# A change to a kernel

A Trainium2 kernel in Tile for eight cores. Each change is traced through the code before it is run; then its result is given, and at the end why.

## The inputs

From the reference program:

~~~python
kernel_name = 'mk_audio_tower_d1_tok_aud1d768_r4_2fd6ad'
~~~

The reference program's inputs, by name, type and shape, before any split over the cores:

~~~text
x: bfloat16 [64, 4000]
L0_tok_conv_w0: bfloat16 [128, 1, 10]
L0_tok_ln_g0: bfloat16 [128]
L0_tok_ln_b0: bfloat16 [128]
L0_tok_conv_w1: bfloat16 [128, 128, 3]
L0_tok_ln_g1: bfloat16 [128]
L0_tok_ln_b1: bfloat16 [128]
L0_tok_conv_w2: bfloat16 [128, 128, 3]
L0_tok_ln_g2: bfloat16 [128]
L0_tok_ln_b2: bfloat16 [128]
L0_tok_conv_w3: bfloat16 [128, 128, 3]
L0_tok_ln_g3: bfloat16 [128]
L0_tok_ln_b3: bfloat16 [128]
L0_tok_conv_w4: bfloat16 [128, 128, 3]
L0_tok_ln_g4: bfloat16 [128]
L0_tok_ln_b4: bfloat16 [128]
L0_tok_conv_w5: bfloat16 [128, 128, 2]
L0_tok_ln_g5: bfloat16 [128]
L0_tok_ln_b5: bfloat16 [128]
L0_tok_conv_w6: bfloat16 [128, 128, 2]
L0_tok_ln_g6: bfloat16 [128]
L0_tok_ln_b6: bfloat16 [128]
L0_tok_fln_g: bfloat16 [128]
L0_tok_fln_b: bfloat16 [128]
L0_tok_proj_w: bfloat16 [128, 192]
L0_tok_proj_b: bfloat16 [192]
L0_attn_Wq: bfloat16 [192, 192]
L0_attn_bq: bfloat16 [192]
L0_attn_Wk: bfloat16 [192, 192]
L0_attn_bk: bfloat16 [192]
L0_attn_Wv: bfloat16 [192, 192]
L0_attn_bv: bfloat16 [192]
L0_attn_Wo: bfloat16 [192, 192]
L0_attn_bo: bfloat16 [192]
L0_ffn_router_w: bfloat16 [192, 8]
L0_ffn_w_gate: bfloat16 [8, 192, 192]
L0_ffn_w_up: bfloat16 [8, 192, 192]
L0_ffn_w_down: bfloat16 [8, 192, 192]
L0_ffn_ws_gate: bfloat16 [192, 768]
L0_ffn_ws_up: bfloat16 [192, 768]
L0_ffn_ws_down: bfloat16 [768, 192]
L0_ffn_sg_w: bfloat16 [192, 1]
L0_ffn_sg_b: bfloat16 [1]
~~~

## The kernel

This version passes the check below. Parts that the changes do not touch are left out, as marked.

~~~python
import numpy as np
import concourse.bass as bass
from concourse import mybir
F = mybir.dt.float32
H = mybir.dt.float16
B = mybir.dt.bfloat16
I32 = mybir.dt.int32
A = mybir.AluOpType
AF = mybir.ActivationFunctionType
AX = mybir.AxisListType
MAGIC = 1597463007.0
BIG = 30000.0
EPS = 1e-5
def input_shard_spec():
    return {"x": (("core_a", "core_b", "hbm"), None)}
def _consts():
# ... lines 17 to 20 left out
    hi = np.float32(np.float16(EPS * 1024.0))
    c[0, 512:516] = hi
    c[1, 512:516] = EPS * 1024.0 - hi
    r = np.sqrt(EPS * 128.0) * 1024.0
    hi = np.float32(np.float16(r))
    c[0, 516:520] = hi
    c[1, 516:520] = r - hi
    c[:, 520] = 1.0 / 128.0
    c[:, 521] = -1.0 / 128.0
    for n in range(96):
        c[32 * (n // 24) + n % 24, 928 + n] = 1.0
    for j in range(4):
        for u in range(2):
            c[97 + u, 544 + 32 * j + 16 + u] = 1.0
            c[99 + u, 672 + 32 * j + 16 + u] = 1.0
    t = np.arange(128) % 32
    u = np.where(t < 12, 0, 1)
    c[96, 800:928] = 1.0
    c[97, 800:928] = np.where(u != 0, -BIG, 0.0)
    c[98, 800:928] = np.where(u != 1, -BIG, 0.0)
# ... lines 41 to 46 stand in the diff
    V, S, P, G = nc.vector, nc.scalar, nc.tensor, nc.gpsimd
    def g(name):
        return ins["L0_" + name]
    def mk(ap, off, dims):
        return bass.AP(ap.tensor, ap.offset + off, [list(ap.ap[0])] + [list(d) for d in dims])
    with tc.sbuf_pool(name="w", bufs=1) as wp, tc.sbuf_pool(name="act", bufs=1) as ap_, tc.sbuf_pool(name="tmp", bufs=2) as tp:
        xt = wp.tile([128, 256], B, name="xt")
        x = ins["x"][:, :].flatten()
        cst = wp.tile([128, 1024], H, name="cst")
        ctab = nc.inline_tensor(_consts(), name="consts")
        w0 = wp.tile([128, 10], B, name="w0")
        gbr = wp.tile([16, 128], B, name="gbr")
        g0B = wp.tile([128, 128], B, name="g0B")
        b0r = wp.tile([1, 128], B, name="b0r")
        gB = {l: wp.tile([128, 128], B, name=f"gB{l}") for l in (4, 5, 6)}
# ... lines 62 to 74 stand in the diff
            nc.sync.dma_start(out=wr[l][:], in_=g(f"tok_conv_w{l}")[:, :, :].rearrange("o i k -> o (i k)"))
        for l in range(7):
            G.dma_start(out=gbr[l : l + 1, :], in_=g(f"tok_ln_g{l}")[:].unsqueeze(0))
            G.dma_start(out=gbr[8 + l : 9 + l, :], in_=g(f"tok_ln_b{l}")[:].unsqueeze(0))
        G.dma_start(out=gbr[7:8, :], in_=g("tok_fln_g")[:].unsqueeze(0))
        G.dma_start(out=gbr[15:16, :], in_=g("tok_fln_b")[:].unsqueeze(0))
        for l in (4, 5, 6):
            nc.sync.dma_start(out=gB[l][:], in_=g(f"tok_ln_g{l}")[:].unsqueeze(0).to_broadcast([128, 128]))
        idt = cst[:, 0:128]
        cen = cst[:, 128:256]
        k10 = cst[:, 384:512]
        epsr = cst[:, 512:516]
        epsq = cst[:, 516:520]
        pinv = cst[:, 520:521]
        pw = wp.tile([128, 192], B, name="pw")
        pbr = wp.tile([1, 192], B, name="pbr")
        nc.sync.dma_start(out=pw[:], in_=g("tok_proj_w")[:, :])
        nc.sync.dma_start(out=pbr[:], in_=g("tok_proj_b")[:].unsqueeze(0))
        wn = {}
        for n in ("q", "k", "v", "o"):
            wn[n] = wp.tile([96, 2, 192], B, name=f"wn{n}")
            nc.sync.dma_start(out=wn[n][:], in_=g(f"attn_W{n}")[:, :].rearrange("(c p) e -> p c e", p=96))
        wqk = {n: wp.tile([101, 2, 12, 32], B, name=f"w{n}T") for n in ("q", "k")}
        wvT = wp.tile([97, 2, 192], B, name="wvT")
        woT = wp.tile([128, 3, 192], B, name="woT")
        won = wp.tile([96, 2, 12, 32], B, name="won")
        bor = wp.tile([1, 192], B, name="bor")
        for n in ("q", "k"):
            G.memset(wqk[n][:], 0.0)
            nc.sync.dma_start(out=wqk[n][96:97, 0, :, 0:16], in_=g(f"attn_b{n}")[:].rearrange("(o h d) -> o h d", o=1, d=16))
        G.memset(won[:], 0.0)
        nc.sync.dma_start(out=wvT[96:97, 0, :], in_=g("attn_bv")[:].unsqueeze(0))
        nc.sync.dma_start(out=bor[:], in_=g("attn_bo")[:].unsqueeze(0))
        rw = wp.tile([97, 2, 9], B, name="rw")
        G.memset(rw[:], 0.0)
        nc.sync.dma_start(out=rw[0:96, :, 0:8], in_=g("ffn_router_w")[:, :].rearrange("(c p) e -> p c e", p=96))
        nc.sync.dma_start(out=rw[0:96, :, 8:9], in_=g("ffn_sg_w")[:, :].rearrange("(c p) e -> p c e", p=96))
        nc.sync.dma_start(out=rw[96:97, 0, 8:9], in_=g("ffn_sg_b")[:].unsqueeze(0))
        wgu = []
        for n in ("gate", "up"):
            t = wp.tile([96, 2, 2304], B, name=f"w{n}")
# ... lines 116 to 121 left out
            wgu.append(t)
        wd = wp.tile([128, 18, 192], B, name="wd")
        nc.sync.dma_start(out=wd[:, 0:12, :], in_=g("ffn_w_down")[:, :, :].rearrange("e h d -> (e h) d").rearrange("(m p) d -> p m d", p=128))
        nc.sync.dma_start(out=wd[:, 12:18, :], in_=g("ffn_ws_down")[:, :].rearrange("(m p) d -> p m d", p=128))
        mhalf = wp.tile([128, 8], F, name="mhalf")
        G.memset(mhalf[:], -0.5)
        h0 = [ap_.tile([128, 2, 800], H, name=f"h0_{b}") for b in range(4)]
        h1 = [ap_.tile([128, 2, 400], H, name=f"h1_{b}") for b in range(4)]
        h2 = [ap_.tile([128, 2, 200], H, name=f"h2_{b}") for b in range(4)]
        h3 = [ap_.tile([128, 2, 100], H, name=f"h3_{b}") for b in range(4)]
        h4 = [ap_.tile([128, 4, 50], H, name=f"h4_{b}") for b in range(2)]
        h5 = ap_.tile([128, 8, 24], H, name="h5")
        h6 = ap_.tile([128, 4, 32], H, name="h6")
        G.memset(h6[:], 0.0)
        for t in h3:
# ... lines 137 to 400 stand in the diff
            def sb(shape, dt, name):
                return ap_.tile(shape, dt, name=name)
            h6f = h6[:].rearrange("p c t -> p (c t)")
            sq6 = sb([128, 128], H, "sq6")
            V.tensor_tensor(sq6[:], h6f, h6f, A.mult)
            x1p = bank("a", bufs=2)
            P.matmul(x1p[:, 0:194], h6f, pP[:], start=True, stop=True)
            P.matmul(x1p[:, 256:257], k10, epsr[:, 0:1], start=True, stop=False, skip_group_check=True)
            P.matmul(x1p[:, 256:257], sq6[:], pinv, start=False, stop=True, skip_group_check=True)
            mst = sb([128, 3], F, "mst")
            V.tensor_copy(mst[:, 0:2], x1p[:, 192:194])
            vf = sb([128, 1], F, "vf")
            V.scalar_tensor_tensor(vf[:], mst[:, 0:1], mst[:, 1:2], x1p[:, 256:257], A.mult, A.add)
            rf = sb([128, 1], F, "rf")
            G.tensor_tensor(rf[:], vf[:], mhalf[:, 0:1], A.pow)
            x1 = sb([128, 192], F, "x1")
            V.scalar_tensor_tensor(x1[:], x1p[:, 0:192], rf[:], pbias[:], A.mult, A.add)
            def layernorm(xin, name):
# ... lines 419 to 422 left out
                ve = sb([128, 1], F, name + "ve")
                V.tensor_scalar(ve[:], mv[:, 1:2], EPS, None, A.add)
                r = sb([128, 1], F, name + "r")
                G.tensor_tensor(r[:], ve[:], mhalf[:, 0:1], A.pow)
                xn = sb([128, 192], H, name + "xn")
                V.tensor_scalar(xn[:], xin, mv[:, 0:1], r[:], A.subtract, A.mult)
# ... lines 429 to 431 left out
            G.dma_start(out=xnT[96:101, 0, :], in_=cst[96:101, 800:928])
            tps = bank("t", H)
            for ec in range(2):
                P.transpose(tps[0:96, 128 * ec : 128 * ec + 128], xn1[:, 96 * ec : 96 * ec + 96], idt)
            V.tensor_copy(xnT[0:96].rearrange("p c t -> p (c t)"), tps[0:96, 0:256])
            x1b = sb([128, 192], F, "x1b")
            G.tensor_tensor(x1b[:], x1[:], bob[:], A.add)
            qkT = {}
            for n in ("q", "k"):
                qp = bank("a", bufs=2)
                for i in range(3):
                    for ec in range(2):
                        K = 101 if ec == 0 else 96
                        P.matmul(
                            qp[:, 128 * i : 128 * i + 128],
                            wqk[n][0:K, ec, 4 * i : 4 * i + 4, :].rearrange("p h d -> p (h d)"),
                            xnT[0:K, ec, :],
                            start=(ec == 0),
                            stop=(ec == 1),
                        )
                t = sb([128, 3, 128], H, n + "T")
                if n == "q":
                    S.activation(t[:].rearrange("p i t -> p (i t)"), qp[:, 0:384], AF.Copy, scale=0.25)
# ... lines 455 to 457 left out
            vp = bank("a", bufs=2)
            P.matmul(vp[:, 0:192], xnT[0:97, 0, :], wvT[0:97, 0, :], start=True, stop=False)
            P.matmul(vp[:, 0:192], xnT[0:96, 1, :], wvT[0:96, 1, :], start=False, stop=True)
            vpad = sb([128, 12, 32], H, "vpad")
            G.memset(vpad[:], 0.0)
            S.activation(vpad[:, :, 0:16], vp[:, 0:192].rearrange("p (h d) -> p h d", d=16), AF.Copy)
            sp = ps.tile([128, 4, 512], F, name="sp", tag="s4")
# ... lines 465 to 477 left out
            V.tensor_reduce(mx[:], spv, AX.X, A.max)
            sd = sb([128, 4, 3, 24], F, "sd")
            V.tensor_tensor(sd[:].rearrange("p j i t -> p j (i t)").rearrange("p j (i t) -> p j i t", i=3), spv, mx[:].unsqueeze(3).to_broadcast([128, 4, 3, 24]), A.subtract)
            ex = sb([128, 12, 24], F, "ex")
            S.activation(ex[:].rearrange("p h t -> p (h t)"), sd[:].rearrange("p j i t -> p (j i t)"), AF.Exp)
            sm = sb([128, 12], F, "sm")
            V.tensor_reduce(sm[:], ex[:], AX.X, A.add)
# ... lines 485 to 487 left out
            G.memset(en[:], 0.0)
            V.tensor_tensor(en[:, :, 0:24], ex[:], rc[:].unsqueeze(2).to_broadcast([128, 12, 24]), A.mult)
# ... lines 490 to 515 left out
            tps = bank("t", H)
# ... lines 517 to 526 left out
            nb = sb([128, 1], F, "nb")
# ... lines 528 to 547 left out
            for lo, hi in pieces:
# ... lines 549 to 576 left out
                hz = tp.tile([128, 480], H, name="hz")
# ... lines 578 to 589 left out
            with tc.collective(replica_groups=[list(range(8))], shared_outs=[every[:]], sems=1) as cc:
                (recv,) = cc.sems
                cc.remote_dma_broadcast_einops(every[:], yo[:], remote_sem=recv, repeat="R p f -> S p R f")
                cc.wait_inc(recv, 16, acquire=[every[:]])
            nc.sync.dma_start(out=out[:, :, :].rearrange("(r b) s d -> (b s) r d", r=8), in_=every[:])
~~~

## The check

Each version is built for the chip and then run in the instruction-level simulator with its race detector on. The run must end, and the outputs must be finite and agree with the reference within bounds. A version can fail by a data race, a semaphore race, a deadlock, NaN or inf, wrong values, a read of memory that it has not written, or a refusal by the build. The simulator fills memory that was never written with NaN and refuses most reads of bytes that still belong to an earlier tile. Tile gives a tile its slot at its first write; tiles of one tag take their slots in the order in which the code first writes them, while other ready work may be reordered; a deadlock over slots is found when the kernel is built.

## Change 1, to the kernel above

~~~diff
--- before.py
+++ after.py
@@ -41,6 +41,76 @@
     c[99, 800:928] = u == 0
     c[100, 800:928] = u == 1
     return c.astype(np.float16)
+class _Buf:
+    def __init__(self, tag, make):
+        self.tag, self.make, self.ops, self.t = tag, make, [], None
+class _Sched:
+    def __init__(self, caps):
+        self.caps, self.ops = caps, []
+    TAIL = {"PE": 0.27, "ACT": 0.15, "DVE": 0.15, "POOL": 0.12, "SRC": 0.0}
+    def add(self, eng, hold, fn, deps=(), bufs=(), extra=0.0):
+        i = len(self.ops)
+        self.ops.append(dict(eng=eng, hold=hold, fn=fn, deps=[d for d in deps if d is not None], bufs=list(bufs), extra=extra))
+        for b in bufs:
+            b.ops.append(i)
+        return i
+    def run(self):
+        ops = self.ops
+        n = len(ops)
+        succ = [[] for _ in ops]
+        for i, o in enumerate(ops):
+            for d in o["deps"]:
+                succ[d].append(i)
+        prio = [0.0] * n
+        for i in reversed(range(n)):
+            o = ops[i]
+            prio[i] = o["hold"] + self.TAIL[o["eng"]] + o["extra"] + max((prio[j] for j in succ[i]), default=0.0)
+        done = [None] * n
+        free = {}
+        ring = {}
+        todo = set(range(n))
+        while todo:
+            best = None
+            cand = {}
+            for i in sorted(todo):
+                o = ops[i]
+                if any(done[d] is None for d in o["deps"]):
+                    continue
+                r = 0.0
+                for d in o["deps"]:
+                    lat = self.TAIL[ops[d]["eng"]]
+                    if ops[d]["eng"] == o["eng"] == "PE":
+                        lat = 0.0
+                    r = max(r, done[d] + lat)
+                ok = True
+                for b in o["bufs"]:
+                    if b.t is None:
+                        q = ring.setdefault(b.tag, [])
+                        if len(q) >= self.caps[b.tag]:
+                            old = q[len(q) - self.caps[b.tag]]
+                            if any(done[j] is None for j in old.ops):
+                                ok = False
+                                break
+                            r = max(r, max(done[j] + self.TAIL[ops[j]["eng"]] for j in old.ops))
+                if ok:
+                    cand.setdefault(o["eng"], []).append((r, i))
+            for e, l in cand.items():
+                t0 = max(free.get(e, 0.0), min(r for r, _ in l))
+                i = max((i for r, i in l if r <= t0 + 1e-9), key=lambda i: (prio[i], -i))
+                if best is None or t0 < best[0]:
+                    best = (t0, e, i)
+            t0, e, i = best
+            o = ops[i]
+            for b in o["bufs"]:
+                if b.t is None:
+                    ring.setdefault(b.tag, []).append(b)
+                    b.t = b.make()
+            if o["fn"] is not None:
+                o["fn"]()
+            done[i] = t0 + o["hold"]
+            free[e] = done[i] if e != "SRC" else 0.0
+            todo.discard(i)
+        return max(done)
 def kernel(tc, ins, outs):
     nc = tc.nc
     out = outs[0]
@@ -62,13 +132,12 @@
         ks = [10, 3, 3, 3, 3, 2, 2]
         wr = [None] + [wp.tile([128, 128 * ks[l]], B, name=f"wr{l}") for l in range(1, 7)]
         V.memset(xt[96:128, :], 0.0)
-        nc.sync.dma_start(out=xt[0:96, 0:255], in_=bass.AP(x.tensor, x.offset, [[250, 96], [1, 255]]))
+        S.dma_start(out=w0[:], in_=g("tok_conv_w0")[:, :, :].rearrange("o i k -> o (i k)"))
+        nc.sync.dma_start(out=xt[0:127, 0:255], in_=bass.AP(x.tensor, x.offset, [[250, 127], [1, 255]]))
         S.dma_start(out=cst[:, 0:256], in_=ctab[:, 0:256])
-        S.dma_start(out=w0[:], in_=g("tok_conv_w0")[:, :, :].rearrange("o i k -> o (i k)"))
-        nc.sync.dma_start(out=xt[96:127, 0:255], in_=bass.AP(x.tensor, x.offset + 96 * 250, [[250, 31], [1, 255]]))
-        G.dma_start(out=xt[127:128, 0:250], in_=bass.AP(x.tensor, x.offset + 31750, [[250, 1], [1, 250]]))
+        nc.sync.dma_start(out=xt[127:128, 0:250], in_=bass.AP(x.tensor, x.offset + 31750, [[250, 1], [1, 250]]))
+        G.dma_start(out=b0r[:], in_=g("tok_ln_b0")[:].unsqueeze(0))
         G.dma_start(out=g0B[:], in_=g("tok_ln_g0")[:].unsqueeze(0).to_broadcast([128, 128]))
-        G.dma_start(out=b0r[:], in_=g("tok_ln_b0")[:].unsqueeze(0))
         nc.sync.dma_start(out=wr[1][:], in_=g("tok_conv_w1")[:, :, :].rearrange("o i k -> o (i k)"))
         S.dma_start(out=cst[:, 384:1024], in_=ctab[:, 384:1024])
         for l in range(2, 7):
@@ -137,264 +206,394 @@
             G.memset(t[:, :, 99:100], 0.0)
         for t in h4:
             G.memset(t[:, :, 49:50], 0.0)
-        def halley(v, p, T, out_ap, pool_tag):
-            y0 = tp.tile([128, T], F, name="y0", tag=pool_tag + "y0")
-            a = tp.tile([128, T], F, name="ha", tag=pool_tag + "a")
-            w = tp.tile([128, T], F, name="hw", tag=pool_tag + "w")
-            z = tp.tile([128, T], F, name="hz", tag=pool_tag + "z")
-            V.tensor_scalar(y0[0:p].bitcast(I32), v.bitcast(I32), -0.5, MAGIC, A.mult, A.add)
-            V.tensor_tensor(a[0:p], v, y0[0:p], A.mult)
-            V.tensor_tensor(w[0:p], a[0:p], y0[0:p], A.mult)
-            V.scalar_tensor_tensor(z[0:p], w[0:p], -10.0 / 3.0, w[0:p], A.add, A.mult)
-            V.scalar_tensor_tensor(out_ap, z[0:p], 5.0, y0[0:p], A.add, A.mult)
+        MH = {}
         with tc.psum_pool(name="psA", bufs=1) as ps:
-            def bank(tag, dt=F, bufs=None):
-                bufs = bufs or {"c": 3, "bc": 2, "var": 2, "prep": 1}[tag]
-                return ps.tile([128, 512 if dt == F else 1024], dt, name=tag, tag=tag, bufs=bufs)
-            wz = wp.tile([128, 192], B, name="wz")
+            caps = {"c": 3, "bc": 2, "var": 2, "prep": 1}
+            sc = _Sched(caps)
+            add = sc.add
+            def buf(tag, dt=F):
+                return _Buf(tag, lambda: ps.tile([128, 512 if dt == F else 1024], dt, name=tag, tag=tag, bufs=caps[tag]))
+            def act_t(n, ptr=0, psum=True):
+                return ((61 if psum else 112) + n) / 1200.0 + 0.093 * ptr
+            def dve_t(n, rate=1.0, ptr=0):
+                return (62 + n / rate) / 960.0 + 0.06 * ptr
+            def pe_t(n, k=1, warm=True):
+                return k * max(0.03, n / (2400.0 if warm else 1200.0)) + 0.02
+            src = lambda t: add("SRC", t, None)
+            d_w0, d_x, d_c, d_b0, d_g0 = src(3.0), src(3.4), src(3.3), src(4.0), src(4.2)
+            d_wr = [None] + [src(4.2 + 0.4 * l) for l in range(1, 7)]
+            d_gb = src(12.0)
+            d_c2 = src(4.5)
+            d_tail = src(12.0)
+            d_qk = src(16.0)
+            def wt_(shape, dt, name):
+                return wp.tile(shape, dt, name=name)
+            wz, sel, xsT = wt_([128, 192], B, "wz"), wt_([1, 101], B, "sel"), wt_([101, 8, 16, 5], H, "xsT")
+            w0c, idb, bdg, xT = wt_([128, 10], H, "w0c"), wt_([128, 128], B, "idb"), wt_([55, 100], H, "bdg"), wt_([55, 640], B, "xT")
+            cenG, wpad = wt_([128, 128], H, "cenG"), wt_([101, 10, 128], H, "wpad")
+            prod, v0, v0e, r0 = wt_([128, 50, 10], F, "prod"), wt_([128, 50], F, "v0"), wt_([128, 50], F, "v0e"), wt_([128, 50], F, "r0")
+            y0, ha, hw, hz_ = (wt_([128, 50], F, f"hal{i}") for i in range(4))
+            xs = wt_([128, 50, 10], H, "xs")
             V.memset(wz[:], 0.0)
-            sel = wp.tile([1, 101], B, name="sel")
             V.memset(sel[:], 0.0)
             V.memset(sel[:, 100:101], 1.0)
-            xsT = wp.tile([101, 8, 16, 5], H, name="xsT")
             V.memset(xsT[96:101].rearrange("p a b c -> p (a b c)"), 1.0)
-            V.tensor_copy(wz[:, 90:100], w0[:])
-            c_w = bank("var")
-            P.matmul(c_w[:, 0:10], cen, w0[:], start=True, stop=True)
-            w0c = wp.tile([128, 10], H, name="w0c")
-            V.tensor_copy(w0c[:], c_w[:, 0:10])
-            xT_ps = bank("bc", B)
             xa = xt[:]
-            idb = wp.tile([128, 128], B, name="idb")
-            V.tensor_copy(idb[:], idt)
-            for gblk in range(5):
-                P.transpose(xT_ps[0:55, 128 * gblk : 128 * gblk + 128], xt[:, 50 * gblk : 50 * gblk + 55], idb[:])
-            gps = bank("var")
-            for j in range(10):
-                P.matmul(gps[0:55, 10 * j : 10 * j + 10], wz[:, 90 - 5 * j : 145 - 5 * j], w0c[:], start=True, stop=True)
-            bdg = wp.tile([55, 100], H, name="bdg")
-            V.tensor_scalar(bdg[:], gps[0:55, 0:100], 1.0 / 128.0, None, A.mult)
-            xT = wp.tile([55, 640], B, name="xT")
-            S.activation(xT[:], xT_ps[0:55, 0:640], AF.Copy)
-            gx = bank("bc")
-            for gblk in range(5):
-                P.matmul(
-                    gx[:, 100 * gblk : 100 * gblk + 100],
-                    xT[:, 128 * gblk : 128 * gblk + 128],
-                    bdg[:],
-                    start=True,
-                    stop=True,
-                )
-            cenG = wp.tile([128, 128], H, name="cenG")
-            V.scalar_tensor_tensor(cenG[:], g0B[:], 0.375, cen, A.mult, A.mult)
-            xwin = mk(xa, 0, [[5, 50], [1, 10]])
-            prod = wp.tile([128, 50, 10], F, name="prod")
-            V.tensor_tensor(prod[:], gx[:, 0:500].rearrange("p (t k) -> p t k", k=10), xwin, A.mult)
-            v0 = wp.tile([128, 50], F, name="v0")
-            V.tensor_reduce(v0[:], prod[:], AX.X, A.add)
-            v0e = wp.tile([128, 50], F, name="v0e")
-            V.tensor_scalar(v0e[:], v0[:], 0.0, EPS, A.max, A.add)
-            r0 = wp.tile([128, 50], F, name="r0")
-            halley(v0e[:], 128, 50, r0[:], "p")
-            xs = wp.tile([128, 50, 10], H, name="xs")
-            xsT_ps = bank("bc", H)
-            for ga, gb_ in ((0, 3), (3, 5)):
-                V.tensor_tensor(
-                    xs[:, 10 * ga : 10 * gb_, :],
-                    mk(xa, 50 * ga, [[5, 10 * (gb_ - ga)], [1, 10]]),
-                    r0[:, 10 * ga : 10 * gb_].unsqueeze(2).to_broadcast([128, 10 * (gb_ - ga), 10]),
-                    A.mult,
-                )
-                for gblk in range(ga, gb_):
-                    P.transpose(
-                        xsT_ps[0:100, 128 * gblk : 128 * gblk + 128],
-                        xs[:, 10 * gblk : 10 * gblk + 10, :].rearrange("p a b -> p (a b)"),
-                        idt,
-                    )
-                src = xsT_ps[0:100, 128 * ga : 128 * gb_].rearrange("p (g b i) -> p b i g", g=gb_ - ga, b=8)
-                if ga == 0:
-                    S.activation(xsT[0:100, :, :, ga:gb_], src, AF.Copy)
+            o_idb = add("DVE", 0.1, lambda: V.tensor_copy(idb[:], idt), [d_c])
+            bxT = buf("bc", B)
+            o_xt = []
+            for gb_ in range(5):
+                o_xt.append(
+                    add(
+                        "PE",
+                        0.11,
+                        lambda gb_=gb_: P.transpose(bxT.t[0:55, 128 * gb_ : 128 * gb_ + 128], xt[:, 50 * gb_ : 50 * gb_ + 55], idb[:]),
+                        [o_idb, d_x],
+                        [bxT],
+                    )
+                )
+            o_wz = add("DVE", 0.07, lambda: V.tensor_copy(wz[:, 90:100], w0[:]), [d_w0])
+            bcw = buf("var")
+            o_cw = add("PE", 0.05, lambda: P.matmul(bcw.t[:, 0:10], cen, w0[:], start=True, stop=True), [d_c, d_w0], [bcw])
+            o_w0c = add("DVE", 0.07, lambda: V.tensor_copy(w0c[:], bcw.t[:, 0:10]), [o_cw], [bcw])
+            bgp = buf("var")
+            def f():
+                for j in range(10):
+                    P.matmul(bgp.t[0:55, 10 * j : 10 * j + 10], wz[:, 90 - 5 * j : 145 - 5 * j], w0c[:], start=True, stop=True)
+            o_gp = add("PE", 0.5, f, [o_w0c, o_wz], [bgp])
+            o_bdg = add("DVE", 0.17, lambda: V.tensor_scalar(bdg[:], bgp.t[0:55, 0:100], 1.0 / 128.0, None, A.mult), [o_gp], [bgp])
+            halves = ((0, 3), (3, 5))
+            bgx = buf("bc")
+            bxs = buf("bc", H)
+            o_xsT = []
+            chain = []
+            for hi_, (ga, ge) in enumerate(halves):
+                n = ge - ga
+                T0, T1 = 10 * ga, 10 * ge
+                o_, i_ = (lambda ga=ga, ge=ge: xT[:, 128 * ga : 128 * ge]), (lambda ga=ga, ge=ge: bxT.t[0:55, 128 * ga : 128 * ge])
+                if hi_ == 0:
+                    o_c = add("ACT", act_t(128 * n), lambda o_=o_, i_=i_: S.activation(o_(), i_(), AF.Copy), o_xt[ga:ge], [bxT])
                 else:
-                    V.tensor_copy(xsT[0:100, :, :, ga:gb_], src)
-            wpad = wp.tile([101, 10, 128], H, name="wpad")
-            for lo, hi in ((0, 4), (4, 8), (8, 10)):
-                wpp = bank("c")
-                for j in range(lo, hi):
-                    o = wpp[0:101, 128 * (j - lo) : 128 * (j - lo) + 128]
-                    P.matmul(o, wz[:, 90 - 10 * j : 191 - 10 * j], cenG[:], start=True, stop=False)
-                    P.matmul(o, sel[:], b0r[:], start=False, stop=True)
-                S.activation(wpad[:, lo:hi, :].rearrange("p a b -> p (a b)"), wpp[0:101, 0 : 128 * (hi - lo)], AF.Copy)
-            gb_ps = bank("prep", B)
-            P.transpose(gb_ps[:, 0:16], gbr[:], idb[0:16, 0:16])
-            gb = wp.tile([128, 16], F, name="gb")
-            V.tensor_copy(gb[:], gb_ps[:, 0:16])
-            wt = [None]
+                    o_c = add("DVE", dve_t(128 * n), lambda o_=o_, i_=i_: V.tensor_copy(o_(), i_()), o_xt[ga:ge], [bxT])
+                og = []
+                for q in range(ga, ge):
+                    og.append(
+                        add(
+                            "PE",
+                            0.1,
+                            lambda q=q: P.matmul(bgx.t[:, 100 * q : 100 * q + 100], xT[:, 128 * q : 128 * q + 128], bdg[:], start=True, stop=True),
+                            [o_c, o_bdg],
+                            [bgx],
+                        )
+                    )
+                win_ = lambda T0=T0, T1=T1: mk(xa, 5 * T0, [[5, T1 - T0], [1, 10]])
+                o = add(
+                    "DVE",
+                    dve_t(100 * n),
+                    lambda T0=T0, T1=T1, win_=win_: V.tensor_tensor(
+                        prod[:, T0:T1], bgx.t[:, 10 * T0 : 10 * T1].rearrange("p (t k) -> p t k", k=10), win_(), A.mult
+                    ),
+                    og,
+                    [bgx],
+                )
+                o = add("DVE", dve_t(100 * n), lambda T0=T0, T1=T1: V.tensor_reduce(v0[:, T0:T1], prod[:, T0:T1], AX.X, A.add), [o])
+                sl = slice(T0, T1)
+                steps = [
+                    lambda sl=sl: V.tensor_scalar(v0e[:, sl], v0[:, sl], 0.0, EPS, A.max, A.add),
+                    lambda sl=sl: V.tensor_scalar(y0[:, sl].bitcast(I32), v0e[:, sl].bitcast(I32), -0.5, MAGIC, A.mult, A.add),
+                    lambda sl=sl: V.tensor_tensor(ha[:, sl], v0e[:, sl], y0[:, sl], A.mult),
+                    lambda sl=sl: V.tensor_tensor(hw[:, sl], ha[:, sl], y0[:, sl], A.mult),
+                    lambda sl=sl: V.scalar_tensor_tensor(hz_[:, sl], hw[:, sl], -10.0 / 3.0, hw[:, sl], A.add, A.mult),
+                    lambda sl=sl: V.scalar_tensor_tensor(r0[:, sl], hz_[:, sl], 5.0, y0[:, sl], A.add, A.mult),
+                ]
+                for fn in steps:
+                    o = add("DVE", dve_t(10 * n), fn, [o])
+                o = add(
+                    "DVE",
+                    dve_t(100 * n),
+                    lambda T0=T0, T1=T1, win_=win_: V.tensor_tensor(
+                        xs[:, T0:T1, :], win_(), r0[:, T0:T1].unsqueeze(2).to_broadcast([128, T1 - T0, 10]), A.mult
+                    ),
+                    [o],
+                )
+                def f(ga=ga, ge=ge):
+                    for q in range(ga, ge):
+                        P.transpose(
+                            bxs.t[0:100, 128 * q : 128 * q + 128],
+                            xs[:, 10 * q : 10 * q + 10, :].rearrange("p a b -> p (a b)"),
+                            idt,
+                        )
+                o = add("PE", 0.11 * n, f, [o], [bxs])
+                def f(ga=ga, ge=ge, hi_=hi_):
+                    i = bxs.t[0:100, 128 * ga : 128 * ge].rearrange("p (g b i) -> p b i g", g=ge - ga, b=8)
+                    if hi_ == 0:
+                        S.activation(xsT[0:100, :, :, ga:ge], i, AF.Copy)
+                    else:
+                        V.tensor_copy(xsT[0:100, :, :, ga:ge], i)
+                o_xsT.append(add("ACT" if hi_ == 0 else "DVE", act_t(128 * n) if hi_ == 0 else dve_t(128 * n), f, [o], [bxs]))
+            o_cG = add("DVE", 0.2, lambda: V.scalar_tensor_tensor(cenG[:], g0B[:], 0.375, cen, A.mult, A.mult), [d_g0, d_c])
+            o_wpad = []
+            for lo, hi in ((0, 3), (3, 6), (6, 9), (9, 10)):
+                bw = buf("c")
+                def f(lo=lo, hi=hi, bw=bw):
+                    for j in range(lo, hi):
+                        o = bw.t[0:101, 128 * (j - lo) : 128 * (j - lo) + 128]
+                        P.matmul(o, wz[:, 90 - 10 * j : 191 - 10 * j], cenG[:], start=True, stop=False)
+                        P.matmul(o, sel[:], b0r[:], start=False, stop=True)
+                o = add("PE", 0.21 * (hi - lo), f, [o_cG, o_wz, d_b0], [bw])
+                o_wpad.append(
+                    add(
+                        "ACT",
+                        act_t(128 * (hi - lo)),
+                        lambda lo=lo, hi=hi, bw=bw: S.activation(
+                            wpad[:, lo:hi, :].rearrange("p a b -> p (a b)"), bw.t[0:101, 0 : 128 * (hi - lo)], AF.Copy
+                        ),
+                        [o],
+                        [bw],
+                    )
+                )
+            gb = wt_([128, 16], F, "gb")
+            bgb = buf("prep", B)
+            o = add("PE", 0.05, lambda: P.transpose(bgb.t[:, 0:16], gbr[:], idb[0:16, 0:16]), [o_idb, d_gb], [bgb])
+            o_gb = add("DVE", 0.08, lambda: V.tensor_copy(gb[:], bgb.t[:, 0:16]), [o], [bgb])
+            wt = [None] + [wt_([128, ks[l], 128], H, f"wt{l}") for l in range(1, 7)]
+            o_wt = [None]
             for l in range(1, 7):
                 k = ks[l]
-                wps = bank("prep")
-                wv = wr[l][:].rearrange("o (i k) -> o k i", k=k)
-                for q in range(k):
-                    P.matmul(wps[:, 128 * q : 128 * q + 128], wv[:, q, :], cen, start=True, stop=True)
-                t = wp.tile([128, k, 128], H, name=f"wt{l}")
-                V.tensor_copy(t[:].rearrange("p a b -> p (a b)"), wps[:, 0 : 128 * k])
-                wt.append(t)
+                bw = buf("prep")
+                def f(l=l, k=k, bw=bw):
+                    wv = wr[l][:].rearrange("o (i k) -> o k i", k=k)
+                    for q in range(k):
+                        P.matmul(bw.t[:, 128 * q : 128 * q + 128], wv[:, q, :], cen, start=True, stop=True)
+                o = add("PE", 0.11 * k, f, [d_c, d_wr[l]], [bw])
+                o_wt.append(
+                    add(
+                        "DVE",
+                        dve_t(128 * k),
+                        lambda l=l, k=k, bw=bw: V.tensor_copy(wt[l][:].rearrange("p a b -> p (a b)"), bw.t[:, 0 : 128 * k]),
+                        [o],
+                        [bw],
+                    )
+                )
             def conv0(pr):
-                rhs = xsT[:, 2 * pr : 2 * pr + 2, :, :].rearrange("p b i g -> p (b i g)")
-                for lo, hi in ((0, 3), (3, 6), (6, 9), (9, 10)):
-                    c = bank("c")
-                    for j in range(lo, hi):
-                        P.matmul(c[:, 160 * (j - lo) : 160 * (j - lo) + 160], wpad[:, j, :], rhs, start=True, stop=True)
-                    o = h0[pr][:].rearrange("p b (m j) -> p j b m", j=10)[:, lo:hi]
-                    S.activation(
-                        o,
-                        c[:, 0 : 160 * (hi - lo)].rearrange("p (j b m) -> p j b m", b=2, m=80),
-                        AF.Gelu,
-                    )
-            def unit(l, N, rhs_of, out_ap, nb, Lq, dcopy=False):
+                outs_ = []
+                for gi, (lo, hi) in enumerate(((0, 3), (3, 6), (6, 9), (9, 10))):
+                    c = buf("c")
+                    n = hi - lo
+                    def f(lo=lo, hi=hi, c=c):
+                        rhs = xsT[:, 2 * pr : 2 * pr + 2, :, :].rearrange("p b i g -> p (b i g)")
+                        for j in range(lo, hi):
+                            P.matmul(c.t[:, 160 * (j - lo) : 160 * (j - lo) + 160], wpad[:, j, :], rhs, start=True, stop=True)
+                    o = add("PE", 0.09 * n, f, o_xsT + [o_wpad[gi]], [c])
+                    def f(lo=lo, hi=hi, c=c):
+                        S.activation(
+                            h0[pr][:].rearrange("p b (m j) -> p j b m", j=10)[:, lo:hi],
+                            c.t[:, 0 : 160 * (hi - lo)].rearrange("p (j b m) -> p j b m", b=2, m=80),
+                            AF.Gelu,
+                        )
+                    outs_.append(add("ACT", act_t(160 * n), f, [o], [c]))
+                return outs_
+            def unit(l, N, rhs_of, out_ap, nb, deps, dcopy=False):
                 k = ks[l]
-                c = bank("c")
-                for q in range(k):
-                    P.matmul(c[:, 0:N], wt[l][:, q, :], rhs_of(q), start=(q == 0), stop=(q == k - 1))
-                cs = tp.tile([128, N], H, name="cs", tag="cs", bufs=6)
-                sq = tp.tile([128, N], B, name="sq", tag="sq", bufs=4)
-                if dcopy:
-                    V.tensor_copy(cs[:], c[:, 0:N])
-                else:
-                    S.activation(cs[:], c[:, 0:N], AF.Copy)
-                V.tensor_tensor(sq[:], cs[:], cs[:], A.mult)
+                c, v, bc = buf("c"), buf("var"), buf("bc")
                 T = (N + 127) // 128
                 M = min(N, 128)
                 offs = [min(128 * i, N - M) for i in range(T)]
-                v = bank("var")
-                P.matmul(v[0:M, 0:T], k10[:, 0:M], epsr[:, 0:T], start=True, stop=False, skip_group_check=True)
-                for i, o in enumerate(offs):
-                    P.matmul(v[0:M, i : i + 1], sq[:, o : o + M], pinv, start=False, stop=True, skip_group_check=True)
-                rs = tp.tile([128, T], H, name="rs", tag="rs", bufs=6)
-                ve = tp.tile([128, T], F, name="ve", tag="ve", bufs=6)
-                V.tensor_copy(ve[0:M, :], v[0:M, 0:T])
-                G.tensor_tensor(rs[0:M, :], ve[0:M, :], mhalf[0:M, 0:T], A.pow)
-                bc = bank("bc")
-                for i, o in enumerate(offs):
-                    lo = 0 if i == 0 else 128 * i - o
-                    P.matmul(
-                        bc[:, o + lo : o + M],
-                        rs[0:M, i : i + 1].to_broadcast([M, 128]),
-                        idt[0:M, lo:M],
-                        start=True,
-                        stop=True,
-                    )
-                cn = tp.tile([128, N], H, name="cn", tag="cn", bufs=4)
-                V.scalar_tensor_tensor(cn[:], cs[:], gb[:, l : l + 1], bc[:, 0:N], A.mult, A.mult)
-                S.activation(out_ap, cn[:].rearrange("p (b n) -> p b n", b=nb), AF.Gelu, bias=gb[:, 8 + l : 9 + l])
-            def punit(l, M, wins, out_ap, in_dims):
+                cs, cn = ap_.tile([128, N], H, name="cs"), ap_.tile([128, N], H, name="cn")
+                sq = ap_.tile([128, N], B, name="sq")
+                rs, ve = ap_.tile([128, T], H, name="rs"), ap_.tile([128, T], F, name="ve")
+                def f():
+                    for q in range(k):
+                        P.matmul(c.t[:, 0:N], wt[l][:, q, :], rhs_of(q), start=(q == 0), stop=(q == k - 1))
+                o = add("PE", pe_t(N, k), f, list(deps) + [o_wt[l]], [c])
+                if dcopy:
+                    o_cs = add("DVE", dve_t(N), lambda: V.tensor_copy(cs[:], c.t[:, 0:N]), [o], [c])
+                else:
+                    o_cs = add("ACT", act_t(N), lambda: S.activation(cs[:], c.t[:, 0:N], AF.Copy), [o], [c])
+                o = add("DVE", dve_t(N, 2), lambda: V.tensor_tensor(sq[:], cs[:], cs[:], A.mult), [o_cs])
+                def f():
+                    P.matmul(v.t[0:M, 0:T], k10[:, 0:M], epsr[:, 0:T], start=True, stop=False, skip_group_check=True)
+                    for i, o in enumerate(offs):
+                        P.matmul(v.t[0:M, i : i + 1], sq[:, o : o + M], pinv, start=False, stop=True, skip_group_check=True)
+                o = add("PE", 0.03 * (T + 1), f, [o, d_c2], [v])
+                o = add("DVE", dve_t(T), lambda: V.tensor_copy(ve[0:M, :], v.t[0:M, 0:T]), [o], [v])
+                o = add("POOL", 0.36 + 0.16 * T, lambda: G.tensor_tensor(rs[0:M, :], ve[0:M, :], mhalf[0:M, 0:T], A.pow), [o])
+                def f():
+                    for i, o in enumerate(offs):
+                        lo = 0 if i == 0 else 128 * i - o
+                        P.matmul(
+                            bc.t[:, o + lo : o + M],
+                            rs[0:M, i : i + 1].to_broadcast([M, 128]),
+                            idt[0:M, lo:M],
+                            start=True,
+                            stop=True,
+                        )
+                o = add("PE", pe_t(128, T), f, [o], [bc])
+                o = add(
+                    "DVE",
+                    dve_t(N, 1, 1),
+                    lambda: V.scalar_tensor_tensor(cn[:], cs[:], gb[:, l : l + 1], bc.t[:, 0:N], A.mult, A.mult),
+                    [o, o_gb],
+                    [bc],
+                )
+                return add(
+                    "ACT",
+                    act_t(N, 1, False),
+                    lambda: S.activation(out_ap, cn[:].rearrange("p (b n) -> p b n", b=nb), AF.Gelu, bias=gb[:, 8 + l : 9 + l]),
+                    [o],
+                )
+            def punit(l, M, wins, out_ap, in_dims, deps):
                 k = ks[l]
                 T = len(wins)
-                c = bank("c")
-                P.matmul(
-                    c[0:M, :].rearrange("p (t n) -> p t n", n=256)[:, 0:T, 128:129],
-                    k10[:, 0:M],
-                    epsq[:, 0:T].unsqueeze(2),
-                    start=True,
-                    stop=False,
-                    skip_group_check=True,
-                )
+                c, z = buf("c"), buf("bc")
+                var, rs = ap_.tile([128, T], F, name="pv"), ap_.tile([128, T], F, name="prs")
+                jk, cs, dg = (ap_.tile([128, T, n_], d_, name=nm) for n_, d_, nm in ((129, B, "jk"), (128, H, "pcs"), (128, H, "dg")))
+                def f():
+                    P.matmul(
+                        c.t[0:M, :].rearrange("p (t n) -> p t n", n=256)[:, 0:T, 128:129],
+                        k10[:, 0:M],
+                        epsq[:, 0:T].unsqueeze(2),
+                        start=True,
+                        stop=False,
+                        skip_group_check=True,
+                    )
+                    for t in range(T):
+                        for q in range(k):
+                            P.matmul(
+                                c.t[0:M, 256 * t : 256 * t + 128],
+                                wins[t](q),
+                                wt[l][:, q, :],
+                                start=(q == 0),
+                                stop=(q == k - 1),
+                                skip_group_check=True,
+                            )
+                o_c = add("PE", pe_t(128, T * k, False), f, list(deps) + [o_wt[l], d_c2], [c])
+                o_v = [
+                    add(
+                        "ACT",
+                        act_t(129) + 0.19,
+                        lambda t=t: S.activation(
+                            jk[0:M, t, :], c.t[0:M, 256 * t : 256 * t + 129], AF.Square, scale=128.0**-0.5, accum_out=var[0:M, t : t + 1]
+                        ),
+                        [o_c],
+                        [c],
+                    )
+                    for t in range(T)
+                ]
+                o_cs = add(
+                    "DVE",
+                    dve_t(128 * T),
+                    lambda: V.tensor_tensor(
+                        cs[0:M],
+                        c.t[0:M, :].rearrange("p (t n) -> p t n", n=256)[:, 0:T, 0:128],
+                        gB[l][0:M].unsqueeze(1).to_broadcast([M, T, 128]),
+                        A.mult,
+                    ),
+                    [o_c],
+                    [c],
+                )
+                o_r = add("POOL", 0.36 + 0.16 * T, lambda: G.tensor_tensor(rs[0:M, :], var[0:M, :], mhalf[0:M, 0:T], A.pow), o_v)
+                def f():
+                    for t in range(T):
+                        P.matmul(z.t[:, 100 * t : 100 * t + M], gbr[:], idt[0:16, 8 + l : 9 + l].to_broadcast([16, M]), start=True, stop=False)
+                o_b = add("PE", pe_t(M, T), f, [d_gb, o_c], [z])
+                oz = []
                 for t in range(T):
-                    for q in range(k):
-                        P.matmul(c[0:M, 256 * t : 256 * t + 128], wins[t](q), wt[l][:, q, :], start=(q == 0), stop=(q == k - 1), skip_group_check=True)
-                var = tp.tile([128, T], F, name="pv", tag="pv", bufs=4)
-                jk = tp.tile([128, T, 129], B, name="jk", tag="jk", bufs=2)
-                for t in range(T):
-                    S.activation(jk[0:M, t, :], c[0:M, 256 * t : 256 * t + 129], AF.Square, scale=128.0**-0.5, accum_out=var[0:M, t : t + 1])
-                cs = tp.tile([128, T, 128], H, name="pcs", tag="pcs", bufs=4)
-                V.tensor_tensor(
-                    cs[0:M],
-                    c[0:M, :].rearrange("p (t n) -> p t n", n=256)[:, 0:T, 0:128],
-                    gB[l][0:M].unsqueeze(1).to_broadcast([M, T, 128]),
-                    A.mult,
-                )
-                rs = tp.tile([128, T], F, name="prs", tag="prs", bufs=4)
-                G.tensor_tensor(rs[0:M, :], var[0:M, :], mhalf[0:M, 0:T], A.pow)
-                z = bank("bc")
-                dg = tp.tile([128, T, 128], H, name="dg", tag="dg", bufs=4)
-                for t in range(T):
-                    zz = z[:, 100 * t : 100 * t + M]
-                    V.tensor_scalar(dg[0:M, t, 0:M], idt[0:M, 0:M], rs[0:M, t : t + 1], None, A.mult)
-                    P.matmul(zz, gbr[:], idt[0:16, 8 + l : 9 + l].to_broadcast([16, M]), start=True, stop=False)
-                    P.matmul(zz, cs[0:M, t, :], dg[0:M, t, 0:M], start=False, stop=True)
-                S.activation(out_ap, mk(z[:], 0, in_dims), AF.Gelu)
+                    o = add("DVE", 0.16, lambda t=t: V.tensor_scalar(dg[0:M, t, 0:M], idt[0:M, 0:M], rs[0:M, t : t + 1], None, A.mult), [o_r])
+                    oz.append(
+                        add(
+                            "PE",
+                            pe_t(M, 1, False),
+                            lambda t=t: P.matmul(z.t[:, 100 * t : 100 * t + M], cs[0:M, t, :], dg[0:M, t, 0:M], start=False, stop=True),
+                            [o, o_cs, o_b],
+                            [z],
+                        )
+                    )
+                return add("ACT", act_t(100 * T), lambda: S.activation(out_ap, mk(z.t[:], 0, in_dims), AF.Gelu), oz, [z])
             def taps(h, Lq):
                 return lambda q: h[:, :, q : q + 2 * Lq - 1 : 2]
             def win(flat, M):
                 return lambda q: flat[:, q : q + 2 * M - 1 : 2]
-            for pr in range(4):
-                conv0(pr)
+            o0 = [conv0(pr) for pr in range(4)]
+            o1, o2, o3, o4, o5 = {}, {}, {}, {}, {}
             for b in range(8):
                 pr, s = b // 2, b % 2
-                unit(1, 399, lambda q, pr=pr, s=s: h0[pr][:, s, q : q + 797 : 2], h1[pr][:, s : s + 1, 0:399], 1, 399, b in (3, 6))
+                o1[b] = unit(
+                    1, 399, lambda q, pr=pr, s=s: h0[pr][:, s, q : q + 797 : 2], h1[pr][:, s : s + 1, 0:399], 1, o0[pr], b in (3, 6)
+                )
             for pr in range(4):
-                unit(2, 398, taps(h1[pr], 199), h2[pr][:, :, 0:199], 2, 199)
+                o2[pr] = unit(2, 398, taps(h1[pr], 199), h2[pr][:, :, 0:199], 2, [o1[2 * pr], o1[2 * pr + 1]])
             for pr in range(4):
-                unit(3, 198, taps(h2[pr], 99), h3[pr][:, :, 0:99], 2, 99)
+                o3[pr] = unit(3, 198, taps(h2[pr], 99), h3[pr][:, :, 0:99], 2, [o2[pr]])
             for hf in range(2):
                 fl = [h3[2 * hf + t][:].rearrange("p s n -> p (s n)") for t in range(2)]
-                punit(4, 99, [win(f, 99) for f in fl], h4[hf][:, :, 0:49], [[50, 4], [1, 49]])
+                o4[hf] = punit(4, 99, [win(f, 99) for f in fl], h4[hf][:, :, 0:49], [[50, 4], [1, 49]], [o3[2 * hf], o3[2 * hf + 1]])
             for hf in range(2):
                 fl = h4[hf][:].rearrange("p s n -> p (s n)")
-                punit(5, 99, [win(fl, 99)], h5[:, 4 * hf : 4 * hf + 4, :], [[25, 4], [1, 24]])
-            punit(6, 96, [win(h5[:].rearrange("p s n -> p (s n)"), 96)], h6[:, :, 0:24], [[24, 4], [1, 24]])
-            gp = wp.tile([128, 192], H, name="gp")
-            V.tensor_scalar(gp[:], pw[:], gb[:, 7:8], None, A.mult)
-            pps = bank("prep")
-            P.matmul(pps[:, 0:192], cen, gp[:], start=True, stop=True)
-            pP = wp.tile([128, 194], H, name="pP")
-            V.tensor_copy(pP[:, 0:192], pps[:, 0:192])
-            V.tensor_copy(pP[:, 192:194], cst[:, 520:522])
-            fb = wp.tile([128, 1], B, name="fb")
-            V.tensor_copy(fb[:], gb[:, 15:16])
-            ones = cst[96:97, 800:928]
-            onesb = wp.tile([1, 128], B, name="onesb")
+                o5[hf] = punit(5, 99, [win(fl, 99)], h5[:, 4 * hf : 4 * hf + 4, :], [[25, 4], [1, 24]], [o4[hf]])
+            punit(6, 96, [win(h5[:].rearrange("p s n -> p (s n)"), 96)], h6[:, :, 0:24], [[24, 4], [1, 24]], [o5[0], o5[1]])
+            gp, pP, fb, onesb = wt_([128, 192], H, "gp"), wt_([128, 194], H, "pP"), wt_([128, 1], B, "fb"), wt_([1, 128], B, "onesb")
+            pbias, bob = wt_([128, 192], F, "pbias"), wt_([128, 192], F, "bob")
             V.memset(onesb[:], 1.0)
-            bps = bank("prep")
-            P.matmul(bps[:, 0:192], fb[:].to_broadcast([128, 128]), pw[:], start=True, stop=False)
-            P.matmul(bps[:, 0:192], onesb[:], pbr[:], start=False, stop=True)
-            P.matmul(bps[:, 256:448], onesb[:], bor[:], start=True, stop=True)
-            pbias = wp.tile([128, 192], F, name="pbias")
-            bob = wp.tile([128, 192], F, name="bob")
-            V.tensor_copy(pbias[:], bps[:, 0:192])
-            V.tensor_copy(bob[:], bps[:, 256:448])
+            o = add("DVE", 0.18, lambda: V.tensor_scalar(gp[:], pw[:], gb[:, 7:8], None, A.mult), [o_gb, d_tail])
+            bpp = buf("prep")
+            o = add("PE", 0.1, lambda: P.matmul(bpp.t[:, 0:192], cen, gp[:], start=True, stop=True), [o], [bpp])
+            add("DVE", 0.27, lambda: V.tensor_copy(pP[:, 0:192], bpp.t[:, 0:192]), [o], [bpp])
+            add("DVE", 0.07, lambda: V.tensor_copy(pP[:, 192:194], cst[:, 520:522]), [d_c2])
+            o = add("DVE", 0.07, lambda: V.tensor_copy(fb[:], gb[:, 15:16]), [o_gb])
+            bbp = buf("prep")
+            def f():
+                P.matmul(bbp.t[:, 0:192], fb[:].to_broadcast([128, 128]), pw[:], start=True, stop=False)
+                P.matmul(bbp.t[:, 0:192], onesb[:], pbr[:], start=False, stop=True)
+                P.matmul(bbp.t[:, 256:448], onesb[:], bor[:], start=True, stop=True)
+            o = add("PE", 0.3, f, [o, d_tail, d_qk], [bbp])
+            add("DVE", 0.27, lambda: V.tensor_copy(pbias[:], bbp.t[:, 0:192]), [o], [bbp])
+            add("DVE", 0.27, lambda: V.tensor_copy(bob[:], bbp.t[:, 256:448]), [o], [bbp])
             for n in ("q", "k", "v"):
-                tps = bank("prep", B)
-                tv = tps[0:96, 0:384].rearrange("p (c o) -> p c o", c=2)
+                bt = buf("prep", B)
+                def f(n=n, bt=bt):
+                    tv = bt.t[0:96, 0:384].rearrange("p (c o) -> p c o", c=2)
+                    for ec in range(2):
+                        for oc in range(2):
+                            P.transpose(tv[:, ec, 96 * oc : 96 * oc + 96], wn[n][:, oc, 96 * ec : 96 * ec + 96], idb[0:96, 0:96])
+                o = add("PE", 0.4, f, [d_tail, o_idb], [bt])
                 for ec in range(2):
-                    for oc in range(2):
-                        P.transpose(tv[:, ec, 96 * oc : 96 * oc + 96], wn[n][:, oc, 96 * ec : 96 * ec + 96], idb[0:96, 0:96])
-                if n == "v":
-                    V.tensor_copy(wvT[0:96], tv)
-                else:
-                    for ec in range(2):
-                        V.tensor_copy(wqk[n][0:96, ec, :, 0:16], tv[:, ec, :].rearrange("p (h d) -> p h d", d=16))
-                    V.tensor_copy(
-                        wqk[n][97:101, 0].rearrange("p h d -> p (h d)"),
-                        cst[97:101, 0:384],
-                    ) if False else None
+                    def f(n=n, bt=bt, ec=ec):
+                        tv = bt.t[0:96, 0:384].rearrange("p (c o) -> p c o", c=2)
+                        if n == "v":
+                            V.tensor_copy(wvT[0:96, ec], tv[:, ec])
+                        else:
+                            V.tensor_copy(wqk[n][0:96, ec, :, 0:16], tv[:, ec, :].rearrange("p (h d) -> p h d", d=16))
+                    add("DVE", 0.27, f, [o, d_qk], [bt])
             for n, o in (("q", 544), ("k", 672)):
                 for i in range(3):
-                    G.dma_start(
+                    nc.sync.dma_start(
+                        out=wqk[n][97:101, 0, 4 * i : 4 * i + 4, :].bitcast(H).rearrange("p h d -> p (h d)"),
+                        in_=ctab[97:101, o : o + 128],
+                    ) if False else G.dma_start(
                         out=wqk[n][97:101, 0, 4 * i : 4 * i + 4, :].rearrange("p h d -> p (h d)"),
                         in_=cst[97:101, o : o + 128],
                     )
-            for oc in range(2):
-                V.tensor_copy(won[:, oc, :, 0:16], wn["o"][:, oc, :].rearrange("p (h d) -> p h d", d=16))
-            wops = bank("prep", B)
-            wov = wops[:, 0:576].rearrange("p (i o) -> p i o", i=3)
+            o_won = [
+                add("DVE", 0.12, lambda oc=oc: V.tensor_copy(won[:, oc, :, 0:16], wn["o"][:, oc, :].rearrange("p (h d) -> p h d", d=16)), [d_qk])
+                for oc in range(2)
+            ]
+            bwo = buf("prep", B)
+            def f():
+                wov = bwo.t[:, 0:576].rearrange("p (i o) -> p i o", i=3)
+                for i in range(3):
+                    for oc in range(2):
+                        P.transpose(
+                            wov[:, i, 96 * oc : 96 * oc + 96],
+                            won[:, oc, 4 * i : 4 * i + 4, :].rearrange("p h d -> p (h d)"),
+                            idb[0:96, 0:96],
+                        )
+            o = add("PE", 0.6, f, o_won, [bwo])
             for i in range(3):
-                for oc in range(2):
-                    P.transpose(
-                        wov[:, i, 96 * oc : 96 * oc + 96],
-                        won[:, oc, 4 * i : 4 * i + 4, :].rearrange("p h d -> p (h d)"),
-                        idb[0:96, 0:96],
-                    )
-            V.tensor_copy(woT[:], wov)
+                add("DVE", 0.27, lambda i=i: V.tensor_copy(woT[:, i, :], bwo.t[:, 192 * i : 192 * i + 192]), [o], [bwo])
+            E_ = mybir.EngineType
+            with tc.manual_schedule(engines={E_.PE, E_.Activation, E_.DVE, E_.Pool}):
+                print("own schedule", sc.run())
         with tc.psum_pool(name="psB", bufs=1, reuse_waits="tile") as ps:
             def bank(tag, dt=F, bufs=1):
                 return ps.tile([128, 512 if dt == F else 1024], dt, name=tag, tag=tag, bufs=bufs)
~~~

### Trace

1. Hunks in order.
 (a) Adds `_Buf` and `_Sched`, a Python list scheduler with `caps` per PSUM tag.
 (b) Reorders input DMAs: `xt[0:127, 0:255]` is now one transfer, row 127 moves to `nc.sync`, and `w0` comes first on `S`.
 (c) Removes `halley`; the front end, `conv0`, `unit`, `punit` and the weight preparation become closures. PSUM tags are c 3, bc 2, var 2, prep 1. Temporaries of `unit` (`cs`, `cn`, `sq`, `rs`, `ve`) and `punit` (`pv`, `prs`, `jk`, `pcs`, `dg`) move from `tp` with `bufs=6/4/2` to `ap_`, which has `bufs=1`.
 (d) Inside `punit`, both bias matmuls are issued before both `cs` matmuls.
 (e) The closures are emitted by `sc.run()` inside `tc.manual_schedule(engines={PE, Activation, DVE, Pool})`.

2. Input DMAs. Row 126 reads 250·126 = 31500 up to 31755. Row 127 reads 31750 to 32000, the same last element as before. Columns 250 to 254 of row 127 come from `V.memset(xt[96:128, :], 0.0)`. The last transpose reads columns 200 to 254, and `mk(xa, 5 * T0, [[5, T1 - T0], [1, 10]])` ends at 5·49+9 = 254. All are written. The memset and the DMA overlap on rows 96 to 126, and Tile orders that WAW. Sound.

3. Can the scheduler emit a reader before its writer? Tile takes dependencies from emission order, so each closure needs a dep on its producer. `xT` halves need `o_xt[ga:ge]`; `gx` matmuls have `[o_c, o_bdg]`; `bdg` has `o_gp`, which has `o_w0c` and `o_wz`. `conv0` has `o_xsT + [o_wpad[gi]]`, with groups 0:3, 3:6, 6:9, 9:10 matching on both sides. `unit` has `o_wt[l]`, `o_gb` and the previous level: `taps(h1[pr], 199)` reads up to 2+396 = 398, covered by `[o1[2 * pr], o1[2 * pr + 1]]`. `punit(6)` has both `o5`. `gp` has `o_gb`; `fb` has `o_gb`; the `won` transposes have `o_won` but no `o_idb` dep. They read `idb`, yet `o_won` has only `d_qk` at 16.0, while `o_idb` is ready at 3.3, so it is emitted far earlier. No early read appears.

4. PSUM rings. `run` takes a new buffer only if every op of the buffer `caps` back is already placed: `if any(done[j] is None for j in old.ops): ok = False`. So each PSUM slot's previous tile is completely emitted before the next first write, for c, bc, var and prep alike. Lazy `b.make()` creates them in that order. PSUM slots cannot cycle.

5. SBUF slots: does the same protection cover `cs`? `bufs` of the closures holds only `_Buf` objects, `[c]`, `[v]`, `[bc]`. `cs, cn = ap_.tile([128, N], H, name="cs"), ap_.tile([128, N], H, name="cn")` is called once per `unit`, 8+4+4 = 16 times, always with the same name and no tag. The removed lines had `tag="cs", bufs=6`. Here the pool is `tc.sbuf_pool(name="act", bufs=1)`.
 Which tag does an untagged tile get? Elsewhere, `t = wp.tile([96, 2, 2304], B, name=f"w{n}")` makes two live tiles through one variable `t` in a one-buffer pool, so the given name, not the variable, must separate them. Equal names therefore share, as loop tiles do. All sixteen `cs` then have one slot; so do `cn`, `sq`, `rs`, `ve`.

6. Unit trips under the emitted order. Unit 0 on its engines: PE c0, ACT cs0, DVE sq0, PE v0, DVE ve0, POOL pow0, PE bc0, DVE cn0. N = 399, T = 4.
 Model times after cs0 ends: tail 0.15, sq0 0.27 plus 0.15, v0 0.15 plus 0.27, ve0 0.07 plus 0.15, pow0 0.36+0.64 = 1.0 plus 0.12, bc0 0.23 plus 0.27. cn0 becomes ready about 2.8 after cs0.
 Unit 1 depends on the same `o0[0]`, has equal priority and needs only a second c slot of three. ACT's cs1 takes (61+399)/1200 = 0.38. Convolution gelus rank above it, since units hang from them, so the convolutions tend to run first; afterwards c0, c1, c2 go back to back and cs0, cs1, cs2 follow at 0.38 steps.
 sq1 on DVE is therefore ready about 0.4 after sq0, while cn0 is ready more than 2 later. DVE order is sq0, sq1, ..., cn0.

7. Does that order close a cycle? The second `cs` tile gets its slot at its first write, ACT's cs1, which must wait for the last access of the first `cs` tile: cn0, `V.scalar_tensor_tensor(cn[:], cs[:], ...)`. cn0 stands on DVE behind sq1. sq1 reads the second `cs` tile, so it waits for cs1. cs1 → cn0 → sq1 → cs1. The Trainium skill's page on PSUM states that VectorE and ScalarE queues are strict FIFO, so cn0 cannot pass sq1. The cycle needs the emission order to be kept, which is what `manual_schedule` over DVE and Activation asks for by name; the builder's code is not printed. A middle trip (units 4 and 5) and the last (level 3) have the same shape: only one `cs` slot, and several units overlapped up to the `var` cap of two. With six slots before, the overlap fitted.

8. `punit` matmul order, T = 2 for l = 4. `o_b` issues `start=True, stop=False` into z columns 0:99 and then `start=True, stop=False` into columns 100:199 of the same bank. Then `cs` matmuls use `start=False`. The Trainium skill's page on PSUM says a first matmul clears the written bits of the whole 2 KiB bank on its quadrants, and that two groups open at once lose the first one's partial sum. So the second start clears columns 0:99, and the t = 0 product overwrites the bias instead of adding to it. Previously each t finished before the next started. For l = 5 and 6, T = 1 and this does not arise. On a chip it is a value fault if `tok_ln_b4` is not zero; the draw of that input is not printed. These two starts also lack `skip_group_check`, though what that check refuses is not printed.

9. Operand legality and the remaining places. `V.tensor_copy(xsT[0:100...])` reads PSUM as fp16, and reads may be any dtype. The pow on `G` reads `ve`/`var` in SBUF. `woT` copies are three slices of 192, together 576. The dead `if False` branch is not evaluated. `wvT[0:96, ec]` covers both ec. `prod` halves cover T 0:30 and 30:50. These hold.

10. Weighing. Two faults stand: the single `cs` slot, which the scheduler does not model, and the double start in z. The slot cycle is met when the kernel is built, before any value exists, so it ranks first. The z fault would follow if the slots were separate after all. The uncertainty is whether equal names share a slot and whether the manual order is held; both are the likelier reading. The forecast is a deadlock over slots.

Verdict before the run: it deadlocks (chance of passing: 15 in 100).

### Result

The version deadlocked.

~~~text
concourse.bass_interp.DeadlockException: Deadlock detected!
Tile cs_283 (needed by I-597, InstTensorCopy from kernel.py::410) is waiting for a slot of tag 'cs' (without tag= or offset=, a tile's tag is its name) of pool 'act' (bufs=1); all of that tag's slots are held by cs_268.
Tile c_604 (needed by I-605, InstMatmult from kernel.py::407) is waiting for a slot of tag 'c' (without tag= or offset=, a tile's tag is its name) of pool 'psA' (bufs=3); all of that tag's slots are held by c_587, c_593, c_598.
If the tiles on a line above must be live at the same time, raise bufs= for their tag or give some of them another tag.
Core 0, ins I-602, InstActivation from kernel.py::412 deadlocked waiting for instruction I-597, InstTensorCopy from kernel.py::410 to start in instruction I-602
Core 0, ins I-603, InstTensorTensor from kernel.py::413 deadlocked waiting for instruction I-597, InstTensorCopy from kernel.py::410 to start in instruction I-603
Core 0, ins I-606, InstMatmult from kernel.py::407 deadlocked waiting for instruction I-605, InstMatmult from kernel.py::407 to start in instruction I-606
Core 0, ins I-607, InstMatmult from kernel.py::407 deadlocked waiting for instruction I-606, InstMatmult from kernel.py::407 to start in instruction I-607
Core 0, ins I-608, InstTensorTensor from kernel.py::413 deadlocked waiting for instruction I-597, InstTensorCopy from kernel.py::410 to complete in instruction I-608
Core 0, ins I-608, InstTensorTensor from kernel.py::413 deadlocked waiting for instruction I-603, InstTensorTensor from kernel.py::413 to start in instruction I-608
Core 0, ins I-609, InstActivation from kernel.py::412 deadlocked waiting for instruction I-602, InstActivation from kernel.py::412 to start in instruction I-609
Core 0, ins I-610, InstTensorTensor from kernel.py::413 deadlocked waiting for instruction I-602, InstActivation from kernel.py::412 to complete in instruction I-610
[cut]
~~~

## Trying a fix

Steps 5 to 7 found it: tag 'cs' of pool 'act' has bufs=1. Tile ids step by five per `unit`, so cs_283 is likely b = 6, whose `dcopy` is I-597; cs_268 is then b = 3. Distinct tags in `unit` and `punit` cure it; step 8's overlapping z groups are mended too.

~~~diff
--- before.py
+++ after.py
@@ -400,7 +400,8 @@
                 M = min(N, 128)
                 offs = [min(128 * i, N - M) for i in range(T)]
-                cs, cn = ap_.tile([128, N], H, name="cs"), ap_.tile([128, N], H, name="cn")
-                sq = ap_.tile([128, N], B, name="sq")
-                rs, ve = ap_.tile([128, T], H, name="rs"), ap_.tile([128, T], F, name="ve")
+                u = len(sc.ops)
+                cs, cn = ap_.tile([128, N], H, name=f"cs{u}"), ap_.tile([128, N], H, name=f"cn{u}")
+                sq = ap_.tile([128, N], B, name=f"sq{u}")
+                rs, ve = ap_.tile([128, T], H, name=f"rs{u}"), ap_.tile([128, T], F, name=f"ve{u}")
                 def f():
                     for q in range(k):
@@ -447,6 +448,7 @@
                 T = len(wins)
                 c, z = buf("c"), buf("bc")
-                var, rs = ap_.tile([128, T], F, name="pv"), ap_.tile([128, T], F, name="prs")
-                jk, cs, dg = (ap_.tile([128, T, n_], d_, name=nm) for n_, d_, nm in ((129, B, "jk"), (128, H, "pcs"), (128, H, "dg")))
+                u = len(sc.ops)
+                var, rs = ap_.tile([128, T], F, name=f"pv{u}"), ap_.tile([128, T], F, name=f"prs{u}")
+                jk, cs, dg = (ap_.tile([128, T, n_], d_, name=f"{nm}{u}") for n_, d_, nm in ((129, B, "jk"), (128, H, "pcs"), (128, H, "dg")))
                 def f():
                     P.matmul(
@@ -494,10 +496,13 @@
                 )
                 o_r = add("POOL", 0.36 + 0.16 * T, lambda: G.tensor_tensor(rs[0:M, :], var[0:M, :], mhalf[0:M, 0:T], A.pow), o_v)
-                def f():
-                    for t in range(T):
-                        P.matmul(z.t[:, 100 * t : 100 * t + M], gbr[:], idt[0:16, 8 + l : 9 + l].to_broadcast([16, M]), start=True, stop=False)
-                o_b = add("PE", pe_t(M, T), f, [d_gb, o_c], [z])
                 oz = []
                 for t in range(T):
+                    o_b = add(
+                        "PE",
+                        pe_t(M),
+                        lambda t=t: P.matmul(z.t[:, 100 * t : 100 * t + M], gbr[:], idt[0:16, 8 + l : 9 + l].to_broadcast([16, M]), start=True, stop=False),
+                        [d_gb, o_c] + oz,
+                        [z],
+                    )
                     o = add("DVE", 0.16, lambda t=t: V.tensor_scalar(dg[0:M, t, 0:M], idt[0:M, 0:M], rs[0:M, t : t + 1], None, A.mult), [o_r])
                     oz.append(
~~~

Each call owns its temporaries, so no SBUF slot wait can point forward in the emitted order, and the PSUM caps are already modelled. The second z group starts only after the first product. The three wide tiles of sixteen units take about 33 KB per partition and the `punit` tiles about 6 KB; the printed tiles leave ample room. Left-out tail lines and an unseen fault in the manual schedule remain the risk. Chance of passing: 80 in 100.

The patched version passed the check.

The run confirms the patch as a whole; it was not run on a chip. It cures the slot cycle by giving each call's temporaries their own slots, and what it gives up is SBUF room: `cs`, `cn` and `sq` now take about 33 KB per partition in all, where one slot of each took about 2.4 KB. For l = 4 it also gives up issuing the second bias matmul before the first product. No run tested the `z` hunk alone, so step 8's fault is not proven.

## Why change 1 failed

The message states the rule that decides: a tile without `tag=` or `offset=` takes its name as its tag. Before the change, `tag="cs", bufs=6` gave six slots and Tile was free to reorder ready work. `_Sched.run` checks slots for `_Buf` objects only, so its order overlaps units as if `cs` had no limit, and `manual_schedule` keeps that order.

On a chip. The build stops while the instructions are being ordered, so no program exists and nothing reaches a chip.

The trace in hindsight. Steps 5 and 7 decided it: one name, one slot, and a read of the slot's holder placed behind a later unit's work on DVE. The message settles the first doubt of step 10, since equal names share, and the wait of I-603, on DVE like I-597, for I-597 to start bears out the second, that the order is held. Both had been inferences about the builder.

Step 7 is false in "gets its slot at its first write, ACT's cs1": the blocked write is a `V.tensor_copy` on DVE, so no ACT copy is needed to close the cycle. The order "sq0, sq1, ..., cn0" in step 6 leaves out the `dcopy` unit's `cs` copy, which stands on DVE too. If the tile numbers are read as the fix reads them, "cs0, cs1, cs2 follow at 0.38 steps" in step 6 is false as well: the write that comes next for the slot after cs_268, which is b = 3, is that of cs_283, which is b = 6. I-603, an `sq` multiply, is listed as waiting only for that copy to start, so its own `cs` is likely the held tile, and the copy then stands before even the holder's `sq`. Also false in step 7 is "overlapped up to the `var` cap of two": `v` is taken by the variance matmul, after `cs` is written, so `var` does not limit how many units have written `cs`.

The patched version lacks step 8's second fault: the second group in `z` is started only after the first product has closed the first group.

To carry over. When tiles lose their `tag=` and `bufs=` and operations move into a hand-made order, count how many tiles of one name that order keeps live, and check whether the scheduler models their slots as it does those of PSUM.
